# A change to a kernel

A Trainium2 kernel in Tile for eight cores. Each change is traced through the code before it is run; then its result is given, and at the end why.

## The inputs

From the reference program:

~~~python
kernel_name = 'mk_recurrent_d1_jaxref_r4_ee35cf'
_drawn_inputs = setup_float32
def setup_float32(seed: int=0):
    np.random.seed(seed)
    _w = jnp.asarray
    def _L0_attn_setup():
        import jax, jax.numpy as jnp
        import numpy as np
        N_HEADS = 16
        ROPE_BASE = 10000.0
        def _rope(x):
            B, L, H, Dh = x.shape
            half = Dh // 2
            inv_freq = 1.0 / ROPE_BASE ** (jnp.arange(0, half, dtype=jnp.float32) / half)
            ang = jnp.arange(L, dtype=jnp.float32)[:, None] * inv_freq[None, :]
            cos = jnp.concatenate([jnp.cos(ang), jnp.cos(ang)], axis=-1).astype(x.dtype)
            sin = jnp.concatenate([jnp.sin(ang), jnp.sin(ang)], axis=-1).astype(x.dtype)
            cos = cos[None, :, None, :]
            sin = sin[None, :, None, :]
            x1, x2 = (x[..., :half], x[..., half:])
            rot = jnp.concatenate([-x2, x1], axis=-1)
            return x * cos + rot * sin
        key = jax.random.key(0)
        k1, k2, k3 = jax.random.split(key, 3)
        B, L, D = (2, 512, 256)
        x = jax.random.normal(k1, (B, L, D), dtype=jnp.float32)
        w_qkv = jax.random.normal(k2, (3 * D, D), dtype=jnp.float32) * D ** (-0.5)
        w_out = jax.random.normal(k3, (D, D), dtype=jnp.float32) * D ** (-0.5)
        return {'x': x, 'w_qkv': w_qkv, 'w_out': w_out}
    _L0_attn_in = _L0_attn_setup()
    def _L0_ffn_setup():
        import jax, jax.numpy as jnp
        import numpy as np
        B, S, H, E, D = (4, 1024, 256, 8, 64)
        key = jax.random.key(0)
        k0, k1, k2, k3, k4 = jax.random.split(key, 5)
        scale_h = 1.0 / np.sqrt(H)
        scale_d = 1.0 / np.sqrt(D)
        return {'x': jax.random.normal(k0, (B, S, H), dtype=jnp.float32), 'gate_w': jax.random.normal(k1, (E, H), dtype=jnp.float32) * scale_h, 'wg': jax.random.normal(k2, (E, H, D), dtype=jnp.float32) * scale_h, 'wu': jax.random.normal(k3, (E, H, D), dtype=jnp.float32) * scale_h, 'wd': jax.random.normal(k4, (E, D, H), dtype=jnp.float32) * scale_d}
    _L0_ffn_in = _L0_ffn_setup()
    _d = {'L0_attn_x': _L0_attn_in['x'], 'L0_attn_w_qkv': _L0_attn_in['w_qkv'], 'L0_attn_w_out': _L0_attn_in['w_out'], 'L0_ffn_gate_w': _L0_ffn_in['gate_w'], 'L0_ffn_wg': _L0_ffn_in['wg'], 'L0_ffn_wu': _L0_ffn_in['wu'], 'L0_ffn_wd': _L0_ffn_in['wd']}
    _x0 = _d['L0_attn_x']
    _d['L0_attn_x'] = jax.random.normal(jax.random.fold_in(jax.random.key(0), 1), (2, 2048, 256), dtype=_x0.dtype)
    del _x0
    return _d
def setup_float32(seed=0):
    import zlib
    import numpy as np
    out = dict(_drawn_inputs(seed))
    spreads = {}
    factors = {}
    for name, (base, spread) in spreads.items():
        noise = np.random.default_rng([zlib.crc32(name.encode()), seed]).standard_normal(out[name].shape)
        drawn = base * np.exp(spread * noise) if base else spread * noise
        out[name] = jnp.asarray(drawn.astype(out[name].dtype))
    for name, factor in factors.items():
        out[name] = (out[name] * factor).astype(out[name].dtype)
    return out
def setup_inputs():
    return {k: jnp.asarray(v).astype(jnp.bfloat16) for k, v in setup_float32(0).items()}
~~~

## The kernel

This version passes the check below. Lines that stand in the diff are not repeated here, as marked.

~~~python
import numpy as np
import ml_dtypes
import concourse.bass as bass
import concourse.tile as tile
from concourse import mybir
F32 = mybir.dt.float32
BF16 = mybir.dt.bfloat16
ALU = mybir.AluOpType
AF = mybir.ActivationFunctionType
AX = mybir.AxisListType
B, L, D = 2, 2048, 256
H, DH = 16, 16
E, FD = 8, 64
# ... lines 14 to 20 stand in the diff
    half = DH // 2
    inv = (1.0 / np.float32(10000.0) ** (np.arange(half, dtype=np.float32) / half)).astype(np.float32)
    ang = np.arange(L, dtype=np.float32)[:, None] * inv[None, :]
    cos, sin = np.cos(ang), np.sin(ang)
    pos = np.arange(L).reshape(NCH, 128, 4).transpose(0, 2, 1).reshape(-1)
    c8, s8 = cos[pos].T, sin[pos].T
    c16, s16 = np.concatenate([c8, c8]), np.concatenate([s8, s8])
    tk = np.tile(np.concatenate([c16, s16]), (4, 1)).reshape(128, NCH, 512)
    cq = 0.25 * np.tile(np.concatenate([c16, c16]), (4, 1)).reshape(128, NCH, 512)
    sq = 0.25 * np.tile(np.concatenate([s16, s16]), (4, 1)).reshape(128, NCH, 512)
    tk = np.concatenate([tk, tk[:, :3]], axis=1)
    bf = ml_dtypes.bfloat16
    return tk.astype(bf), np.stack([cq, sq], axis=2).astype(bf)
def _expanders():
    keep = np.zeros((16, 16), np.float32)
    rot = np.zeros((16, 16), np.float32)
    for d in range(16):
        keep[d, d] = 1
# ... lines 39 to 51 stand in the diff
    wqkv, wout = ins["L0_attn_w_qkv"], ins["L0_attn_w_out"]
    gate, wg, wu, wd = (ins["L0_ffn_" + n] for n in ("gate_w", "wg", "wu", "wd"))
    out = outs[0]
    tk_np, cs_np = _tables()
    tk_d = nc.inline_tensor(tk_np, name="rope_k")
# ... lines 57 to 69 stand in the diff
        def misc(shape, dtype=F32):
            return ps_m.tile(shape, dtype, tag="m", name="m")
# ... lines 72 to 78 stand in the diff
        def load_x(c):
            off = nc.sync.snap(((pid + c) & 3) * 512)
# ... lines 81 to 94 stand in the diff
        gate_sb = const.tile([E, 256], BF16, name="gate_sb")
# ... lines 96 to 103 stand in the diff
            for src, dst in ((wg, wg_sb), (wu, wu_sb)):
                nc.sync.dma_start(
                    out=dst[:, kk], in_=src[:, kk * 128 : (kk + 1) * 128, :].rearrange("e p d -> p e d")
                )
        wd_sb = const.tile([128, 4, 256], BF16, name="wd_sb")
        nc.sync.dma_start(
# ... lines 110 to 136 stand in the diff
                for b in range(2):
                    nc.tensor.transpose(
                        ps[:, kk, b * 128 : (b + 1) * 128], src[:, b, kk * 128 : (kk + 1) * 128], ident[:]
                    )
            eng(dst, ps[:])
        act_copy = lambda o, i: nc.scalar.copy(out=o, in_=i)
        dve_copy = lambda o, i: nc.vector.tensor_copy(out=o, in_=i)
        xnT = [const.tile([128, 2, 512], BF16, name=f"xnT{c}") for c in range(NCH)]
        va = [const.tile([128, 4, H, 32], BF16, name=f"va{c}") for c in range(NCH)]
# ... lines 146 to 213 stand in the diff
                t = t2 * 2 + i
                for kk in range(2):
                    nc.tensor.matmul(
                        ps[:, i, :],
                        xnT[c][:, kk, t * 128 : (t + 1) * 128],
                        wvT[:, kk, :],
# ... lines 220 to 226 stand in the diff
        xT = const.tile([128, 2, 512], BF16, name="xT")
        oneh = const.tile([128, 4, E], F32, name="oneh")
        gsil = const.tile([128, 4, 256], F32, name="gsil")
        def router0():
            ps = misc([128, 2, E], BF16)
            for kk in range(2):
                nc.tensor.transpose(ps[:, kk, :], gate_sb[:, kk * 128 : (kk + 1) * 128], ident[0:E, 0:E])
            dve_copy(gwT[:], ps[:])
        def router1():
            ps = misc([128, 2, 512], BF16)
            for t in range(4):
                for kk in range(2):
                    nc.tensor.transpose(
                        ps[:, kk, t * 128 : (t + 1) * 128], xr[0][:, t, kk * 128 : (kk + 1) * 128], ident[:]
                    )
            dve_copy(xT[:], ps[:])
        def router2():
            ps = misc([128, 5, E])
            for kk in range(2):
                nc.tensor.matmul(ps[:, 4, :], ones[:], gwT[:, kk, :], start=kk == 0, stop=kk == 1)
            for t in range(4):
                for kk in range(2):
                    nc.tensor.matmul(
                        ps[:, t, :],
                        xT[:, kk, t * 128 : (t + 1) * 128],
                        gwT[:, kk, :],
                        start=kk == 0,
                        stop=kk == 1,
                    )
            raw = work.tile([128, 5, E], F32, name="raw")
            dve_copy(raw[:], ps[:])
            lg = work.tile([128, 4, E], F32, name="lg")
            for t in range(4):
                nc.vector.scalar_tensor_tensor(
                    out=lg[:, t, :],
                    in0=raw[:, 4, :],
                    scalar=nmean0[:, t : t + 1],
                    in1=raw[:, t, :],
                    op0=ALU.mult,
                    op1=ALU.add,
                )
            mx = work.tile([128, 4], F32, name="mx")
            nc.vector.tensor_reduce(out=mx[:], in_=lg[:], axis=AX.X, op=ALU.max)
            eq = work.tile([128, 4, E], F32, name="eq")
            nc.vector.tensor_tensor(
                out=eq[:], in0=lg[:], in1=mx[:].unsqueeze(2).to_broadcast([128, 4, E]), op=ALU.is_equal
            )
            nc.vector.scalar_tensor_tensor(
                out=eq[:], in0=eq[:], scalar=-float(E), in1=iota[:], op0=ALU.mult, op1=ALU.add
            )
            nc.vector.tensor_reduce(out=mx[:], in_=eq[:], axis=AX.X, op=ALU.min)
            nc.vector.tensor_tensor(
                out=oneh[:], in0=eq[:], in1=mx[:].unsqueeze(2).to_broadcast([128, 4, E]), op=ALU.is_equal
            )
        rgs, its, itTs = {}, {}, {}
        def expert_in(t, w):
            ps = misc([128, E, FD])
            for kk in range(2):
                nc.tensor.matmul(ps[:], xnT[0][:, kk, t * 128 : (t + 1) * 128], w[:, kk], start=kk == 0, stop=kk == 1)
            return ps
        def expert0(t):
            pg = expert_in(t, wg_sb)
            rgs[t] = rg = work.tile([128, E, FD], BF16, name="rg")
            nc.vector.scalar_tensor_tensor(
                out=rg[:],
                in0=pg[:],
                scalar=0.0,
                in1=oneh[:, t, :].unsqueeze(2).to_broadcast([128, E, FD]),
                op0=ALU.max,
                op1=ALU.mult,
            )
        def expert1(t):
            pu = expert_in(t, wu_sb)
            rg = rgs.pop(t)
            ru = work.tile([128, E, FD], BF16, name="ru")
            nc.vector.tensor_tensor(out=ru[:], in0=rg[:], in1=pu[:], op=ALU.mult)
            its[t] = it = work.tile([128, E * FD], BF16, name="it")
            nc.gpsimd.tensor_tensor(
                out=it[:], in0=ru[:].rearrange("p e d -> p (e d)"), in1=rg[:].rearrange("p e d -> p (e d)"), op=ALU.mult
            )
        def expert2(t):
            it = its.pop(t)
            ps = misc([128, 4, 128], BF16)
            for b in range(4):
# ... lines 311 to 335 stand in the diff
        def exp_tile(s):
# ... lines 337 to 485 stand in the diff
~~~

## The check

Each version is built for the chip and then run in the instruction-level simulator with its race detector on. The run must end, and the outputs must be finite and agree with the reference within bounds. A version can fail by a data race, a semaphore race, a deadlock, NaN or inf, wrong values, a read of memory that it has not written, or a refusal by the build. The simulator fills memory that was never written with NaN and refuses most reads of bytes that still belong to an earlier tile. Tile gives a tile its slot at its first write; tiles of one tag take their slots in the order in which the code first writes them, while other ready work may be reordered; a deadlock over slots is found when the kernel is built. The race detector takes semaphore waits and drains, with what follows from them, as order. Queue order serves between TensorE's matmuls and transposes, except in the row-tile case below; on another engine it does not order a compute instruction's write after an earlier compute instruction's read, whatever the distance. It also counts as data races, when nothing orders them, two engines on one PSUM bank and 32-partition quadrant, reads included; two matmuls from different row tiles of one tiling mode into one bank and quadrant; and two Pool instructions in which different Q7 cores both read or both write the same 16 partitions, the cores being counted from each operand's start partition. A wait on an engine's compute instruction covers its earlier compute instructions. Most reads of SBUF or PSUM bytes last written under another tensor's name are refused, padding included.

## Change 1, to the kernel above

~~~diff
--- before.py
+++ after.py
@@ -14,7 +14,7 @@
 EPS = 1e-5
 NCH = 4
 RING = 3
-LAST = [(0, 2), (2, 1), (3, 1)]
+PARTS = [(0, 256), (256, 128), (384, 64), (448, 64)]
 def input_shard_spec():
     return {"L0_attn_x": ("core_a", None, None)}
 def _tables():
@@ -39,13 +39,19 @@
     for d in range(8):
         rot[d + 8, d] = -1
         rot[d, d + 8] = 1
-    out = np.zeros((3, 128, 256), np.float32)
-    for h in range(8):
-        r, c = slice(h * 16, h * 16 + 16), h * 32
-        for m, (a, b) in enumerate(((keep, rot), (keep, keep), (rot, rot))):
-            out[m, r, c : c + 16] = a
-            out[m, r, c + 16 : c + 32] = b
+    out = np.zeros((4, 128, 128), np.float32)
+    for h in range(4):
+        for half in (0, 64):
+            r, c = slice(half + h * 16, half + h * 16 + 16), h * 32
+            for m, (a, b) in enumerate(((keep, keep), (rot, rot), (keep, rot), (keep, 0 * keep))):
+                out[m, r, c : c + 16] = a
+                out[m, r, c + 16 : c + 32] = b
     return np.ascontiguousarray(out.transpose(1, 0, 2)).astype(ml_dtypes.bfloat16)
+def _den_rows():
+    sel = np.zeros((128, 128), np.float32)
+    for m in range(128):
+        sel[32 * (m // 32) + 16, m] = 1
+    return sel
 def kernel(tc, ins, outs):
     nc = tc.nc
     x = ins["L0_attn_x"]
@@ -57,13 +63,13 @@
     cs_d = nc.inline_tensor(cs_np, name="rope_q")
     ex_d = nc.inline_tensor(_expanders(), name="expanders")
     id_d = nc.inline_tensor(np.eye(128, dtype=np.float32).astype(ml_dtypes.bfloat16), name="ident")
-    idf_d = nc.inline_tensor(np.eye(128, dtype=np.float32), name="ident_f")
+    sd_d = nc.inline_tensor(_den_rows(), name="den_rows")
     io_d = nc.inline_tensor(np.tile(np.arange(E, dtype=np.float32), (128, 4, 1)), name="iota_e")
     from contextlib import ExitStack
     with ExitStack() as es:
         const = es.enter_context(tc.sbuf_pool(name="const", bufs=1))
         work = es.enter_context(tc.sbuf_pool(name="work", bufs=2))
-        pp = es.enter_context(tc.sbuf_pool(name="pp", bufs=3))
+        pp = es.enter_context(tc.sbuf_pool(name="pp", bufs=6))
         ps_s = es.enter_context(tc.psum_pool(name="ps_s", bufs=RING))
         ps_o = es.enter_context(tc.psum_pool(name="ps_o", bufs=1))
         ps_m = es.enter_context(tc.psum_pool(name="ps_m", bufs=7 - 2 * RING))
@@ -72,7 +78,7 @@
         pid = nc.sync.partition_id()
         xr = [const.tile([128, 4, 256], BF16, name=f"x{c}") for c in range(NCH)]
         w_sb = const.tile([128, 6, 256], BF16, name="w_sb")
-        ex_sb = const.tile([128, 3, 256], BF16, name="ex_sb")
+        ex_sb = const.tile([128, 4, 128], BF16, name="ex_sb")
         ident = const.tile([128, 128], BF16, name="ident")
         tk = const.tile([128, NCH, 512], BF16, name="tk")
         cs = const.tile([128, 2, 512], BF16, name="cs")
@@ -81,14 +87,15 @@
             nc.sync.dma_start(
                 out=xr[c][:], in_=x[0, bass.ds(off, 512), :].rearrange("(p t) d -> p t d", t=4)
             )
+        nc.scalar.dma_start(out=w_sb[:], in_=wqkv[:, :].rearrange("(b p) d -> p b d", p=128))
         load_x(0)
-        nc.scalar.dma_start(out=w_sb[:], in_=wqkv[:, :].rearrange("(b p) d -> p b d", p=128))
-        nc.scalar.dma_start(out=ex_sb[:], in_=ex_d[:, :, :])
-        nc.scalar.dma_start(out=ident[:], in_=id_d[:, :])
+        nc.sync.dma_start(out=ex_sb[:], in_=ex_d[:, :, :])
+        nc.sync.dma_start(out=ident[:], in_=id_d[:, :])
+        load_x(1)
         r = nc.sync.snap(pid & 3)
         nc.sync.dma_start(out=cs[:], in_=cs_d[:, bass.ds(r, 1), :, :].rearrange("p o a n -> p (o a) n"))
         nc.sync.dma_start(out=tk[:], in_=tk_d[:, bass.ds(r, NCH), :])
-        for c in range(1, NCH):
+        for c in range(2, NCH):
             load_x(c)
         wout_sb = const.tile([128, 2, 256], BF16, name="wout_sb")
         nc.sync.dma_start(out=wout_sb[:], in_=wout[:, :].rearrange("(b p) d -> p b d", p=128))
@@ -96,8 +103,8 @@
         nc.sync.dma_start(out=gate_sb[:], in_=gate[:, :])
         iota = const.tile([128, 4, E], F32, name="iota")
         nc.sync.dma_start(out=iota[:], in_=io_d[:, :, :])
-        identf = const.tile([128, 128], F32, name="identf")
-        nc.sync.dma_start(out=identf[:], in_=idf_d[:, :])
+        selden = const.tile([128, 128], F32, name="selden")
+        nc.sync.dma_start(out=selden[:], in_=sd_d[:, :])
         wg_sb = const.tile([128, 2, E, FD], BF16, name="wg_sb")
         wu_sb = const.tile([128, 2, E, FD], BF16, name="wu_sb")
         for kk in range(2):
@@ -110,27 +117,26 @@
             out=wd_sb[:], in_=wd[:, :, :].rearrange("e d h -> (e d) h").rearrange("(b p) h -> p b h", p=128)
         )
         mhalf = const.tile([128, 4], F32, name="mhalf")
-        nc.gpsimd.memset(mhalf[:], -0.5)
         ones = const.tile([128, 128], BF16, name="ones")
-        nc.gpsimd.memset(ones[:], 1.0)
-        wkT = const.tile([128, 2, 512], BF16, name="wkT")
-        wqA = const.tile([128, 2, 512], BF16, name="wqA")
-        wqB = const.tile([128, 2, 512], BF16, name="wqB")
+        wx = [const.tile([128, 3, 2, 128], BF16, name=f"wx{g}") for g in range(4)]
         wvT = const.tile([128, 2, 256], BF16, name="wvT")
         woT = const.tile([128, 2, 256], BF16, name="woT")
+        wo = const.tile([128, 4, 256], BF16, name="wo")
         gwT = const.tile([128, 2, E], BF16, name="gwT")
-        def expand(dst, blk0, m, eng):
+        def expand(g, eng):
             ps = ps_s.tile([128, 2, 512], F32, name="s")
-            for kk in range(2):
-                for b in range(2):
+            pv = ps[:].rearrange("p a (m k n) -> p (a m) k n", m=2, k=2)
+            rows = slice(64 * (g % 2), 64 * (g % 2) + 64)
+            for m in range(3):
+                for kk in range(2):
                     nc.tensor.matmul(
-                        ps[:, kk, b * 256 : (b + 1) * 256],
-                        w_sb[:, blk0 + b, kk * 128 : (kk + 1) * 128],
-                        ex_sb[:, m, :],
+                        pv[:, m, kk, :],
+                        w_sb[rows, g // 2 + (2 if m == 2 else 0), kk * 128 : (kk + 1) * 128],
+                        ex_sb[rows, m, :],
                         start=True,
                         stop=True,
                     )
-            eng(dst[:], ps[:])
+            eng(wx[g][:], pv[:, 0:3])
         def flip(dst, src, eng):
             ps = misc([128, 2, 256], BF16)
             for kk in range(2):
@@ -146,68 +152,65 @@
         kT = [[const.tile([128, 512], BF16, name=f"kT{g}_{c}") for c in range(NCH)] for g in range(4)]
         qT = [const.tile([128, 512], BF16, name=f"qT{g}") for g in range(4)]
         nmean0 = const.tile([128, 4], F32, name="nmean0")
-        for c in range(NCH):
-            nc.gpsimd.memset(va[c][:, :, :, 16:32], 1.0)
-        xns = {}
-        def norm(c):
-            st = work.tile([128, 4, 6], F32, name="st")
-            mv = work.tile([128, 4, 2], F32, name="mv")
+        sts, mvs, rstds, xns = {}, {}, {}, {}
+        def stats(c):
+            sts[c] = st = work.tile([128, 4, 6], F32, name="st")
             for t in range(4):
                 nc.vector.bn_stats(out=st[:, t, :], in_=xr[c][:, t, :])
+        def moments(c):
+            st = sts.pop(c)
+            mvs[c] = mv = work.tile([128, 4, 2], F32, name="mv")
             for t in range(4):
                 nc.vector.bn_aggr(out=mv[:, t, :], in_=st[:, t, :])
             ve = work.tile([128, 4], F32, name="ve")
-            rstd = work.tile([128, 4], F32, name="rstd")
+            rstds[c] = rstd = work.tile([128, 4], F32, name="rstd")
             nc.gpsimd.tensor_scalar(ve[:], mv[:, :, 1], 1.0, EPS, ALU.mult, ALU.add)
             nc.gpsimd.tensor_tensor(out=rstd[:], in0=ve[:], in1=mhalf[:], op=ALU.pow)
+        def normed(c, act_tiles=()):
+            mv, rstd = mvs.pop(c), rstds.pop(c)
             nmr = work.tile([128, 4], F32, name="nmr")
+            eng = nc.vector if c == 0 else nc.gpsimd
             nc.vector.scalar_tensor_tensor(
                 out=nmr[:], in0=mv[:, :, 0], scalar=-1.0, in1=rstd[:], op0=ALU.mult, op1=ALU.mult
             )
+            xns[c] = xn = [const.tile([128, 256], BF16, name=f"xn{c}_{t}") for t in range(4)]
+            for t in range(4):
+                if t in act_tiles:
+                    nc.scalar.activation(
+                        xn[t][:], xr[c][:, t, :], AF.Identity, bias=nmr[:, t : t + 1], scale=rstd[:, t : t + 1]
+                    )
+                else:
+                    eng.tensor_scalar(
+                        xn[t][:], xr[c][:, t, :], rstd[:, t : t + 1], nmr[:, t : t + 1], ALU.mult, ALU.add
+                    )
             if c == 0:
                 nc.vector.tensor_scalar(nmean0[:], mv[:, :, 0], -1.0, None, ALU.mult)
-            xn = work.tile([128, 4, 256], BF16, name="xn")
-            for t in range(4):
-                eng = nc.vector if c == 0 else nc.gpsimd
-                if c == 0 and t == 3:
-                    nc.scalar.activation(
-                        xn[:, t, :], xr[c][:, t, :], AF.Identity, bias=nmr[:, t : t + 1], scale=rstd[:, t : t + 1]
-                    )
-                    continue
-                eng.tensor_scalar(
-                    xn[:, t, :], xr[c][:, t, :], rstd[:, t : t + 1], nmr[:, t : t + 1], ALU.mult, ALU.add
-                )
-            xns[c] = xn
-        def turn(c):
+        def turn(c, order=range(4)):
             xn = xns.pop(c)
             ps = misc([128, 2, 512], BF16)
-            for t in range(4):
+            for t in order:
                 for kk in range(2):
                     nc.tensor.transpose(
-                        ps[:, kk, t * 128 : (t + 1) * 128], xn[:, t, kk * 128 : (kk + 1) * 128], ident[:]
-                    )
-            if c == 0:
-                dve_copy(xnT[c][:, 0], ps[:, 0])
-                act_copy(xnT[c][:, 1], ps[:, 1])
-            else:
-                dve_copy(xnT[c][:], ps[:])
-        def project(dst, w, cols, c):
+                        ps[:, kk, t * 128 : (t + 1) * 128], xn[t][:, kk * 128 : (kk + 1) * 128], ident[:]
+                    )
+            dve_copy(xnT[c][:], ps[:])
+        def project(dst, g, m, c):
             for kk in range(2):
-                nc.tensor.matmul(dst, w[:, kk, cols], xnT[c][:, kk, :], start=kk == 0, stop=kk == 1)
+                nc.tensor.matmul(dst, wx[g][:, m, kk, :], xnT[c][:, kk, :], start=kk == 0, stop=kk == 1)
         def keys(g, c):
             ps = misc([128, 512])
-            project(ps[:], wkT, slice(g * 128, (g + 1) * 128), c)
+            project(ps[:], g, 2, c)
             nc.vector.tensor_tensor(out=kT[g][c][:], in0=ps[:], in1=tk[:, c, :], op=ALU.mult)
         qtmp = {}
-        def queries(g, i):
+        def query_half(g, i, last):
+            if i == 0:
+                qtmp[g] = [work.tile([128, 512], F32, name=f"qtmp{k}") for k in range(2)]
             ps = misc([128, 512])
-            project(ps[:], (wqA, wqB)[i], slice(g * 128, (g + 1) * 128), 0)
-            qtmp[i] = work.tile([128, 512], F32, name=f"qtmp{i}")
-            nc.vector.tensor_tensor(out=qtmp[i][:], in0=ps[:], in1=cs[:, i, :], op=ALU.mult)
+            project(ps[:], g, i, 0)
+            nc.vector.tensor_tensor(out=qtmp[g][i][:], in0=ps[:], in1=cs[:, i, :], op=ALU.mult)
             if i == 1:
-                (nc.vector if g == 0 else nc.gpsimd).tensor_tensor(
-                    out=qT[g][:], in0=qtmp[0][:], in1=qtmp[1][:], op=ALU.add
-                )
+                tmp = qtmp.pop(g)
+                last.tensor_tensor(out=qT[g][:], in0=tmp[0][:], in1=tmp[1][:], op=ALU.add)
         def values(c, t2):
             ps = misc([128, 2, 256])
             for i in range(2):
@@ -220,7 +223,7 @@
                         start=kk == 0,
                         stop=kk == 1,
                     )
-            (act_copy if c == 0 else dve_copy)(
+            dve_copy(
                 va[c][:, 2 * t2 : 2 * t2 + 2, :, 0:16].rearrange("p t h d -> p (t h) d"),
                 ps[:].rearrange("p t (h d) -> p (t h) d", d=16),
             )
@@ -311,25 +314,28 @@
                 nc.tensor.transpose(ps[:, b, :], it[:, b * 128 : (b + 1) * 128], ident[:])
             itTs[t] = itT = work.tile([128, 4, 128], BF16, name="itT")
             dve_copy(itT[:], ps[:])
+        ymoe = const.tile([128, 4, 256], F32, name="ymoe")
         def expert3(t):
             itT = itTs.pop(t)
             py = misc([128, 256])
             for b in range(4):
                 nc.tensor.matmul(py[:], itT[:, b, :], wd_sb[:, b, :], start=b == 0, stop=b == 3)
-            th = work.tile([128, 256], F32, name="th")
-            nc.scalar.activation(th[:], py[:], AF.Tanh, scale=0.5)
+            dve_copy(ymoe[:, t, :], py[:])
+        def silu():
+            th = const.tile([128, 4, 256], F32, name="th")
+            nc.scalar.activation(th[:], ymoe[:], AF.Tanh, scale=0.5)
             nc.vector.scalar_tensor_tensor(
-                out=gsil[:, t, :], in0=th[:], scalar=1.0, in1=py[:], op0=ALU.add, op1=ALU.mult
-            )
-        att = const.tile([128, 4, 256], BF16, name="att")
-        def score_mm(s, g, q0, nq, banks, j):
-            qw = nq * 128
-            for b, (c, ts, h) in enumerate(banks):
+                out=gsil[:], in0=th[:], scalar=1.0, in1=ymoe[:], op0=ALU.add, op1=ALU.mult
+            )
+        attT = [const.tile([128, 512], BF16, name=f"attT{g}") for g in range(4)]
+        def score_mm(s, g, q0, qw, banks, j):
+            for b, (kts, h) in enumerate(banks):
                 rows = slice(32 * h, 32 * h + 32)
+                c, t = divmod(kts[j], 4)
                 nc.tensor.matmul(
                     s[:, b, j * qw : (j + 1) * qw],
-                    kT[g][c][rows, ts[j] * 128 : (ts[j] + 1) * 128],
-                    qT[g][rows, q0 * 128 : q0 * 128 + qw],
+                    kT[g][c][rows, t * 128 : (t + 1) * 128],
+                    qT[g][rows, q0 : q0 + qw],
                     start=True,
                     stop=True,
                 )
@@ -337,149 +343,188 @@
             p = pp.tile([128, 2, 512], BF16, name="p")
             nc.scalar.activation(p[:], s[:], AF.Exp)
             return p
-        def mix_mm(o, p, g, nq, banks, j):
-            qw = nq * 128
-            for b, (c, ts, h) in enumerate(banks):
-                t = ts[j]
+        def mix_mm(o, p, g, qw, banks, j):
+            for b, (kts, h) in enumerate(banks):
+                c, t = divmod(kts[j], 4)
                 nc.tensor.matmul(
                     o[32 * h : 32 * h + 32, :],
                     va[c][:, t, 4 * g + h, :],
                     p[:, b, j * qw : (j + 1) * qw],
-                    start=c == 0 and t == 0,
-                    stop=c == NCH - 1 and t == 3,
+                    start=kts[j] == 0,
+                    stop=kts[j] == 15,
                     tile_position=(0, 32 * h),
                 )
-        def close_group(o, g, q0, nq):
-            oT = work.tile([128, nq * 128], F32, name="oT")
+        oTs = {}
+        def close_copy(o, g, q0, qw):
+            oTs[g, q0] = oT = work.tile([128, qw], F32, name="oT")
             dve_copy(oT[:], o[:])
-            ps = misc([128, nq, 4, 32])
-            for q in range(nq):
-                nc.tensor.transpose(
-                    ps[:, q].rearrange("p h d -> p (h d)"), oT[:, q * 128 : (q + 1) * 128], identf[:]
+        def close_div(g, q0, qw, mul=nc.vector):
+            oT = oTs.pop((g, q0))
+            ps = misc([128, qw])
+            nc.tensor.matmul(ps[:], selden[:], oT[:], start=True, stop=True)
+            rd = work.tile([128, qw], F32, name="rd")
+            nc.vector.reciprocal(rd[:], ps[:])
+            mul.tensor_tensor(out=attT[g][:, q0 : q0 + qw], in0=oT[:], in1=rd[:], op=ALU.mult)
+        fin = const.tile([128, 4, 256], BF16, name="fin")
+        pys = {}
+        def out_mm(q0, n, gs):
+            p0 = q0 % 128
+            if 0 in gs:
+                pys[q0] = misc([128, 256])
+            for g in gs:
+                nc.tensor.matmul(
+                    pys[q0][p0 : p0 + n],
+                    attT[g][:, q0 : q0 + n],
+                    wo[:, g, :],
+                    start=g == 0,
+                    stop=g == 3,
+                    tile_position=(0, p0),
                 )
-            rd = work.tile([128, nq, 4], F32, name="rd")
-            nc.vector.reciprocal(rd[:], ps[:, :, :, 16])
-            nc.vector.tensor_tensor(
-                out=att[:, q0 : q0 + nq, g * 64 : (g + 1) * 64].rearrange("p q (h d) -> p q h d", d=16),
-                in0=ps[:, :, :, 0:16],
-                in1=rd[:].unsqueeze(3).to_broadcast([128, nq, 4, 16]),
-                op=ALU.mult,
-            )
-        fin = const.tile([128, 4, 256], BF16, name="fin")
-        def finish(t):
-            ps = misc([128, 2, 128], BF16)
-            for kk in range(2):
-                nc.tensor.transpose(ps[:, kk, :], att[:, t, kk * 128 : (kk + 1) * 128], ident[:])
-            aT = work.tile([128, 2, 128], BF16, name="aT")
-            dve_copy(aT[:], ps[:])
-            py = misc([128, 256])
-            for kk in range(2):
-                nc.tensor.matmul(py[:], aT[:, kk, :], woT[:, kk, :], start=kk == 0, stop=kk == 1)
+        def finish(q0, n, gs=range(4)):
+            out_mm(q0, n, gs)
+            t, rows = q0 // 128, slice(q0 % 128, q0 % 128 + n)
             sg = work.tile([128, 256], F32, name="sg")
-            nc.vector.tensor_tensor(out=sg[:], in0=py[:], in1=gsil[:, t, :], op=ALU.mult)
-            nc.vector.tensor_tensor(out=fin[:, t, :], in0=sg[:], in1=xr[0][:, t, :], op=ALU.add)
-        def gather(i, q0, nq):
-            every = const.tile([128, 8, nq * 256], BF16, name=f"every{i}")
-            mine = fin[:, q0 : q0 + nq, :].rearrange("p t d -> p (t d)")
-            with tc.collective(replica_groups=[list(range(8))], shared_outs=[every[:]], sems=1) as cc:
+            nc.vector.tensor_tensor(out=sg[rows], in0=pys.pop(q0)[rows], in1=gsil[rows, t, :], op=ALU.mult)
+            nc.vector.tensor_tensor(out=fin[rows, t, :], in0=sg[rows], in1=xr[0][rows, t, :], op=ALU.add)
+        def gather(q0, qw):
+            t0, nt = q0 // 128, max(1, qw // 128)
+            p0, n = q0 % 128, min(qw, 128)
+            every = const.tile([128, 8, nt * 256], BF16, name=f"every{q0}")
+            mine = fin[p0 : p0 + n, t0 : t0 + nt, :].rearrange("p t d -> p (t d)")
+            dst = every[p0 : p0 + n]
+            with tc.collective(replica_groups=[list(range(8))], shared_outs=[dst], sems=1) as cc:
                 (recv,) = cc.sems
-                cc.remote_dma_broadcast_einops(every[:], mine, remote_sem=recv, repeat="R p f -> S p R f")
-                cc.wait_inc(recv, 16, acquire=[every[:]])
+                cc.remote_dma_broadcast_einops(dst, mine, remote_sem=recv, repeat="R p f -> S p R f")
+                cc.wait_inc(recv, 16, acquire=[dst])
             nc.sync.dma_start(
-                out=out[:, :, :].rearrange("b (r p t) d -> p (b r) t d", r=4, t=4)[:, :, q0 : q0 + nq, :],
-                in_=every[:].rearrange("p r (t d) -> p r t d", d=256),
-            )
-        es.enter_context(tc.manual_schedule(engines={mybir.EngineType.PE}))
-        expand(wkT, 2, 0, act_copy)
-        expand(wqA, 0, 1, act_copy)
-        expand(wqB, 0, 2, act_copy)
+                out=out[:, :, :].rearrange("b (r p t) d -> p (b r) t d", r=4, t=4)[
+                    p0 : p0 + n, :, t0 : t0 + nt, :
+                ],
+                in_=dst.rearrange("p r (t d) -> p r t d", d=256),
+            )
+        ET = mybir.EngineType
+        es.enter_context(tc.manual_schedule(engines={ET.PE, ET.DVE, ET.Pool, ET.Activation}))
+        nc.gpsimd.memset(mhalf[:], -0.5)
+        nc.gpsimd.memset(ones[:], 1.0)
+        for c in range(NCH):
+            nc.gpsimd.memset(va[c][:, :, :, 16:32], 1.0)
+        expand(0, act_copy)
+        stats(0)
+        moments(0)
+        stats(1)
+        normed(0, (2, 3))
+        moments(1)
+        turn(0, (0, 2, 1, 3))
+        normed(1)
+        expand(1, act_copy)
         flip(wvT[:], w_sb[:, 4:6, :], act_copy)
-        norm(0)
-        turn(0)
-        queries(0, 0)
-        queries(0, 1)
+        query_half(0, 0, nc.vector)
+        expand(2, act_copy)
+        query_half(0, 1, nc.vector)
         keys(0, 0)
+        expand(3, act_copy)
         values(0, 0)
-        values(0, 1)
-        norm(1)
-        norm(2)
-        pending = []
-        def task(label, fn):
-            pending.append((label, fn))
-        def need(label):
-            while any(l == label for l, _ in pending):
-                pending.pop(0)[1]()
-        for c in range(1, NCH):
-            task(("n", c), lambda c=c: turn(c))
-            task(("k", 0, c), lambda c=c: keys(0, c))
-            task(("v", c), lambda c=c: values(c, 0))
-            task(("v", c), lambda c=c: values(c, 1))
-            if c == 1:
-                task(("n", 3), lambda: norm(3))
-        def wo_prep():
+        def wo_flip():
             flip(woT[:], wout_sb[:], lambda o, i: nc.vector.tensor_scalar(o, i, 0.5, None, ALU.mult))
-        def head_group(g):
+        def wo_pad(half):
+            ps = misc([128, 2, 256])
             for i in range(2):
-                task(("q", g), lambda i=i: queries(g, i))
-            for c in range(NCH):
-                task(("k", g, c), lambda c=c: keys(g, c))
-        head_group(1)
-        task(("w",), wo_prep)
-        for f in (router0, router1, router2):
-            task(("r",), f)
-        head_group(2)
-        for f in (expert0, expert1, expert2, expert3):
-            for t in range(2):
-                task(("e", t), lambda t=t, f=f: f(t))
-        head_group(3)
-        for f in (expert0, expert1, expert2, expert3):
-            for t in range(2, 4):
-                task(("e", t), lambda t=t, f=f: f(t))
+                rows = slice(64 * i, 64 * i + 64)
+                nc.tensor.matmul(ps[:, i, :], ex_sb[rows, 3, :], woT[rows, half, :], start=True, stop=True)
+            dve_copy(wo[:, 2 * half : 2 * half + 2, :], ps[:])
+        def later(f, *args):
+            return lambda: f(*args)
+        def turn_next(c):
+            turn(c)
+            if c < 3:
+                normed(c + 1)
+        def k(g, c):
+            return later(keys, g, c)
+        def q(g, i):
+            return later(query_half, g, i, nc.gpsimd)
+        def v(c, t2):
+            return later(values, c, t2)
+        def e(n, t):
+            return later((expert0, expert1, expert2, expert3)[n], t)
+        def n(c):
+            return later(turn, c)
+        def div(g):
+            return later(close_div, g, 0, 512, nc.gpsimd)
+        side = [n(1), k(0, 1), v(1, 0), n(2), v(1, 1), k(0, 2), n(3), v(2, 0)]
+        side += [k(0, 3), v(2, 1), q(1, 0), v(3, 0), q(1, 1), v(3, 1), k(1, 1), router0]
+        side += [div(0), k(1, 2), wo_flip, later(wo_pad, 0), later(wo_pad, 1), k(1, 3), router1, router2]
+        side += [q(2, 0), q(2, 1), k(2, 0), e(0, 0), e(1, 0), e(0, 1), e(1, 1), k(2, 1)]
+        side += [div(1), k(2, 2), e(2, 0), e(3, 0), e(2, 1), e(3, 1), k(2, 3), e(0, 2)]
+        side += [e(1, 2), q(3, 0), q(3, 1), k(3, 0), e(0, 3), e(1, 3), k(3, 1), k(3, 2)]
+        side += [div(2), k(3, 3), e(2, 2), e(2, 3), e(3, 2), e(3, 3), silu, lambda: None]
         tiles = []
         for g in range(4):
-            for q0, nq in LAST if g == 3 else [(0, 4)]:
-                nkb = 4 // nq
+            for q0, qw in PARTS if g == 3 else [(0, 512)]:
+                nkb = 512 // qw
                 tl = [
-                    (g, q0, nq, [(c, list(range(k * nkb, (k + 1) * nkb)), h) for h in (hh, hh + 1)])
-                    for c in range(NCH)
-                    for k in range(4 // nkb)
+                    (g, q0, qw, [(list(range(m * nkb, (m + 1) * nkb)), h) for h in (hh, hh + 1)])
+                    for m in range(16 // nkb)
                     for hh in (0, 2)
                 ]
-                tiles += [(*x, i == 0, i == len(tl) - 1) for i, x in enumerate(tl)]
+                tiles += [(*t, i == 0, i >= len(tl) - 2) for i, t in enumerate(tl)]
         scored = {}
         def score(ids):
             ids = [i for i in ids if i < len(tiles)]
             for i in ids:
-                g, q0, nq, banks, _, _ = tiles[i]
-                need(("q", g))
-                need(("k", g, banks[0][0]))
+                scored[i] = ps_s.tile([128, 2, 512], F32, name="s")
             for i in ids:
-                scored[i] = ps_s.tile([128, 2, 512], F32, name="s")
-            for j in range(4):
-                for i in ids:
-                    g, q0, nq, banks, _, _ = tiles[i]
-                    if j < 4 // nq:
-                        score_mm(scored[i], g, q0, nq, banks, j)
+                g, q0, qw, banks, _, _ = tiles[i]
+                for j in range(512 // qw):
+                    score_mm(scored[i], g, q0, qw, banks, j)
         score([0, 1])
+        values(0, 1)
+        stats(2)
+        moments(2)
         score([2])
+        keys(1, 0)
+        normed(2)
+        stats(3)
+        moments(3)
+        normed(3)
         o = None
         for i in range(0, len(tiles), 2):
-            g, q0, nq, banks, opens, _ = tiles[i]
+            b = i // 2
+            g, q0, qw, banks, opens, closes = tiles[i]
             p = [exp_tile(scored.pop(i)), exp_tile(scored.pop(i + 1))]
             score([i + 3, i + 4])
             if opens:
-                o = ps_o.tile([128, nq * 128], F32, name="o")
-            need(("v", banks[0][0]))
-            for j in range(4 // nq):
-                for k in range(2):
-                    mix_mm(o, p[k], g, nq, tiles[i + k][3], j)
-            if tiles[i + 1][5]:
-                close_group(o, g, q0, nq)
-                if g == 3:
-                    for t in range(4):
-                        need(("e", t))
-                    for t in range(q0, q0 + nq):
-                        finish(t)
-                    gather(q0, q0, nq)
-            if pending:
-                pending.pop(0)[1]()
+                o = ps_o.tile([128, qw], F32, name="o")
+            for j in range(512 // qw):
+                for kk in range(2):
+                    mix_mm(o, p[kk], g, qw, tiles[i + kk][3], j)
+            if closes:
+                close_copy(o, g, q0, qw)
+            if b < len(side):
+                side[b]()
+            elif b == 56:
+                close_div(3, 0, 256)
+            elif b == 57:
+                finish(0, 128)
+            elif b == 58:
+                finish(128, 128)
+                gather(0, 256)
+            elif b == 60:
+                close_div(3, 256, 128)
+            elif b == 61:
+                finish(256, 128)
+                gather(256, 128)
+            elif b == 62:
+                close_div(3, 384, 64)
+            elif b == 63:
+                finish(384, 64)
+                gather(384, 64)
+                out_mm(448, 64, (0, 1, 2))
+                close_div_last = True
+        oT = oTs.pop((3, 448))
+        ps = ps_s.tile([128, 2, 512], F32, name="s")
+        nc.tensor.matmul(ps[:, 0, 0:64], selden[:], oT[:], start=True, stop=True)
+        rd = work.tile([128, 64], F32, name="rd")
+        nc.vector.reciprocal(rd[:], ps[:, 0, 0:64])
+        nc.vector.tensor_tensor(out=attT[3][:, 448:512], in0=oT[:], in1=rd[:], op=ALU.mult)
+        finish(448, 64, (3,))
+        gather(448, 64)
~~~

### Trace

1. The diff, in order.
 - `PARTS` replaces `LAST`: query parts of 256, 128, 64 and 64 columns.
 - `_expanders` becomes four [128,128] matrices, filled separately in rows 0-63 and 64-127. `_den_rows` is new.
 - `selden` replaces `identf`, pool `pp` has 6 bufs, and loads are reordered.
 - `expand(g)` writes `wx[g]` through a `ps_s` tile, contracting 64 rows. `wo` is a new tile.
 - `norm` splits into `stats`, `moments` and `normed`, with `xn` as const tiles.
 - `query_half`, `keys` and `turn` change operands. `expert3` writes `ymoe`, and `silu` makes `gsil`.
 - Score and mix loops index by key tile. `close_copy`/`close_div` replace `close_group`, and `attT` replaces `att`.
 - `out_mm`/`finish`/`gather` work on row ranges. `wo_pad` is new, in the one-slot tag "m".
 - Four engines are now scheduled manually, with a fixed `side` list and a tail after the loop.

2. Trip counts. Groups 0-2 have nkb 1, so 32 tiles and 16 values of `b` each: 0-47. Group 3 has 16, 8, 4 and 4 tiles, which gives b 48-55, 56-59, 60-61 and 62-63. `side` has seven lines of 8, so 56 entries, b 0-55. `close_copy` for the parts falls at b 55, 59, 61 and 63. The matching `close_div` calls fall at b 56, 60 and 62, and the last division is written out after the loop. Each finds its `oTs` key.

3. Are keys written before they are scored? `score([i + 3, i + 4])` at b touches tiles 2b+3 and 2b+4. Group 0, c=1 begins at tile 8, scored at b=2, and `k(0, 1)` is side[1]. c=2 is tile 16 at b=6, with `k(0, 2)` at side[5]. c=3 is tile 24 at b=10, with its keys at side[8]. Group 1 is first scored at b=14, after queries at side[10] and side[12] and after `keys(1, 0)` in the prologue. Group 2 starts at b=30, with queries at 24 and 25 and keys at 26. Group 3 starts at b=46, with queries at 41 and 42 and keys at 43. Its c=1, 2, 3 come at b=48, 50, 52, with keys at side 46, 47, 49. All are in time.

4. Values: b=4 reads `va[1]` tile 0, written at side[2]. b=6 needs side[4], b=8 side[7], b=10 side[9], b=12 side[11] and b=14 side[13]. Each precedes its use.

5. `expand`, and a question about row tiles. `rows` is 0-63 for even g and 64-127 for odd g, so K is 64. Within one call every matmul uses the same `rows`, so the PSUM tile sees one row tile. The view has m=0,1 in the first bank and m=2 in the second. Consecutive groups take different `ps_s` slots, and expand(3) returns to expand(0)'s slot only after `act_copy` has read it. A copy waiting on the matmuls therefore stands between the two row tiles. This closes.

6. Score matmuls: bank b of a tile holds one head, so one 32-row tile per bank. A slot's next use follows an Exp that waited for its matmuls. No two row tiles meet unordered.

7. `wo_pad`, the same question. The lines are:
 `ps = misc([128, 2, 256])`
 `rows = slice(64 * i, 64 * i + 64)`
 `nc.tensor.matmul(ps[:, i, :], ex_sb[rows, 3, :], woT[rows, half, :], start=True, stop=True)`
 The tile is 2×256 fp32 = 2048 bytes per partition, exactly one bank. For i=0 both operands start at partition 0 with K=64, giving row tile 0. For i=1 they start at partition 64, giving row tile 64, in the same 64-row tiling mode. Both outputs have M=128, so both cover all four quadrants of that bank, in columns 0-255 and 256-511.

8. Does anything order them? They are adjacent TensorE instructions. The second reads only `ex_sb` and `woT`, both ready before the first, and its output columns are disjoint from the first's. The only reader, `dve_copy(wo[:, 2 * half : 2 * half + 2, :], ps[:])`, comes after both. The Trainium skill's PSUM page states that different row tiles may not access one bank at the same time and leaves the synchronisation to software. It reports collisions measured even for writes with other addresses in the bank. The tile framework gives two TensorE instructions queue order only, and the check does not accept that across row tiles. Manual scheduling keeps the two side by side. No wait stands between them, so a conflict follows at side[19] and again at side[20].

9. Arithmetic of the same path: row 64i+16h+d goes to output row 32h+d, and rows 16-31 of each head are zero, so the ones left in `attT` rows 16-31 contribute nothing. `selden` spreads row 32h+16, the denominator, over each head. Values would be right.

10. `out_mm` at p0=64: K=128 and M=64 at `tile_position=(0, p0)`, a column tile on partitions 64-127. The row tile is the full array, so the fault of step 7 does not recur here. `finish` keeps 64-127 in every operand, with one PSUM input.

11. Slot cycle on "m"? At b=63 `finish(384, 64)` has its reader before `out_mm(448, ...)` takes the slot. That slot stays held while the last division uses `ps_s`, and `finish(448, 64, (3,))` frees it. In the prologue each misc tile is evacuated before the next is filled. `rg`, `it` and `itT` have at most two live tiles. No cycle appears.

12. `silu` runs at side[54], after e(3,3) at side[53]. `gsil` is twice the SiLU, and the 0.5 in `wo_flip` balances it. First use is b=57. PSUM holds 6+1+1 banks. Pool's new operands are SBUF tiles starting at partition 0. The 64-partition collective rests on builder behaviour the printed lines do not show.

13. Weighing: order, slots and values hold where they can be traced. The pair of 64-row matmuls in `wo_pad` is unordered on every schedule and shares one bank and all quadrants. The forecast is a data race reported there, with a build refusal of the narrow collective as the remaining, weaker possibility.

Verdict before the run: it fails with a data race (chance of passing: 8 in 100).

### Result

The version failed with a data race.

~~~text
concourse.bass_interp.WorkerRaceCondition: Worker process crashed during simulation: 1 (exit code 1), 2 (exit code 1), 3 (exit code 1), 4 (exit code 1), 5 (exit code 1), 6 (exit code 1), 7 (exit code 1), 8 (exit code 1)
Worker 1 raised bass_rust.PsumBankConflict: PSUM bank conflict (core 0): PE WRITE(m_785) and the earlier PE WRITE(m_785) both use PSUM bank 7, partitions 0-31, and nothing orders them: the earlier instruction is PE instruction #575 and engine PE is only synchronized with PE instructions through #557. PSUM collision: two Tensor Engine matmuls from different row tiles (stationary operands at SBUF partitions 0 and 64, tiling mode 64x128) write the same PSUM bank quadrant (partitions 0-127 and 0-127) without ordering. The PE array runs different row tiles of one tiling mode concurrently; on trn2 t [cut]
Prior Instruction I-786 :  PE Matmult wait:S[DVE_88]>=67 out=[dt.float32@m_785_set:[[512, 128], [1, 256]]] in=[dt.bfloat16@woT_155_set:[[512, 64], [1, 256]], dt.bfloat16@ex_sb_119_set+384:[[512, 64], [1, 128]]] start_tensor_calc=True stop_tensor_calc=True tile_size=(64, 128) tile_position=(0, 0) ldweights=False  layer=timed_kernel
Current Instruction I-787 :  PE Matmult out=[dt.float32@m_785_set+256:[[512, 128], [1, 256]]] in=[dt.bfloat16@woT_155_set+32768:[[512, 64], [1, 256]], dt.bfloat16@ex_sb_119_set+33152:[[512, 64], [1, 128]]] start_tensor_calc=True stop_tensor_calc=True tile_size=(64, 128) tile_position=(64, 0) ldweights=False  update:S[PE_88]+=6 layer=timed_kernel
Prior Instruction Traceback:
File "kernel.py", line 503, in kernel
side[b]()
File "kernel.py", line 436, in <lambda>
return lambda: f(*args)
File "kernel.py", line 433, in wo_pad
nc.tensor.matmul(ps[:, i, :], ex_sb[rows, 3, :], woT[rows, half, :], start=True, stop=True)
Cur
~~~

## Trying a fix

Steps 7 and 8 found this: I-786 and I-787 are `wo_pad`'s pair, tiles (0, 0) and (64, 0), both in `m_785`, bank 7, PE synchronized only through #557. Evacuating each product before the next in one-slot tag "m" supplies the wait. `expand` and `score_mm` are clear.

~~~diff
--- before.py
+++ after.py
@@ -428,9 +428,9 @@
             flip(woT[:], wout_sb[:], lambda o, i: nc.vector.tensor_scalar(o, i, 0.5, None, ALU.mult))
         def wo_pad(half):
-            ps = misc([128, 2, 256])
             for i in range(2):
+                ps = misc([128, 256])
                 rows = slice(64 * i, 64 * i + 64)
-                nc.tensor.matmul(ps[:, i, :], ex_sb[rows, 3, :], woT[rows, half, :], start=True, stop=True)
-            dve_copy(wo[:, 2 * half : 2 * half + 2, :], ps[:])
+                nc.tensor.matmul(ps[:], ex_sb[rows, 3, :], woT[rows, half, :], start=True, stop=True)
+                dve_copy(wo[:, 2 * half + i, :], ps[:])
         def later(f, *args):
             return lambda: f(*args)
~~~

With `ps_m` at one buffer, the second matmul waits for the first copy, which waits for the first matmul, so the row tiles are ordered within a call and between the two calls. The PSUM total is unchanged and each copy precedes the next first write, so no slot cycle arises. The simulation stopped at side[19] or side[20], so the 64-partition collectives and the tail never ran. A second fault there is the main risk. Chance of passing: 82 in 100.

The patched version passed the check.

The run confirms the patch, and that the 64-partition collectives and the tail are accepted by the check; it was not run on a chip. It cures the fault: two tiles in the one-slot tag "m" put a copy's wait between the row tiles. It gives up the adjacent pair and makes four copies where two stood. The forecast's "side[19] or side[20]" is side[19]: the `woT` operands start at column 0, so `half` is 0.

## Why change 1 failed

The deciding rule is on the Trainium skill's PSUM page: different row tiles may not access one bank at the same time, and software must keep them apart. Before the change `woT` was contracted over all 128 partitions in `finish`, one row tile, so no such pair existed.

A chip would be expected to fail too (not run): the page measures error 1004 for such pairs at four or more fp32 columns, and here there are 256.

The trace in hindsight. Steps 7 and 8 decided the case, and they hold. Step 8's second conflict, at side[20], was not reached in the failing run, since the first ended the simulation.

Recounted and right: 128 tiles, b 0-63, 56 `side` entries, `wo_pad` at side[19] and side[20].

Step 12 left the 64-partition collective to unseen builder behaviour, and step 13 kept a build refusal open. The patched version keeps those lines and passes, which settles that doubt for the check. It also keeps the lines of steps 5 and 6, and no row-tile conflict is reported for `expand` or the score matmuls.

To carry over. When a change slices the contraction rows of matmuls that share one PSUM tile, compare the start partition and K of each pair writing the same bank and quadrant. Disjoint columns and queue order do not separate different row tiles of one tiling mode there.
